# A change to a kernel

A Trainium2 kernel in raw Bass. Each change is traced through the code before it is run; then its result is given, and at the end why.

## The inputs

From the reference program:

~~~python
kernel_name = 'mk_xattn_ffn_d1_seqx_r8_f5a9f1'
~~~

The reference program's inputs, by name, type and shape:

~~~text
x: float32 [16, 256, 128]
ctx_1024: float32 [16, 64, 128]
L0_xattn_Wk: float32 [128, 128]
L0_xattn_Wv: float32 [128, 128]
L0_xattn_bv: float32 [128]
L0_xattn_Wq: float32 [128, 128]
L0_xattn_bq: float32 [128]
L0_xattn_Wo: float32 [128, 128]
L0_xattn_bo: float32 [128]
L0_ffn_Wr: float32 [128, 8]
L0_ffn_br: float32 [8]
L0_ffn_W1: float32 [8, 128, 512]
L0_ffn_b1: float32 [8, 512]
L0_ffn_g1: float32 [8, 512]
L0_ffn_be1: float32 [8, 512]
L0_ffn_W2: float32 [8, 512, 128]
L0_ffn_b2: float32 [8, 128]
L0_ffn_g2: float32 [8, 128]
L0_ffn_be2: float32 [8, 128]
~~~

## The kernel

This version passes the check below. Parts that the changes do not touch are left out, as marked.

~~~python
import concourse.bass as bass
import numpy as np
from concourse import mybir
from contextlib import ExitStack
F32, F16, BF16, U32, I32 = (mybir.dt.float32, mybir.dt.float16, mybir.dt.bfloat16, mybir.dt.uint32,
                            mybir.dt.int32)
ALU = mybir.AluOpType
ACT = mybir.ActivationFunctionType
AX = mybir.AxisListType
class Count:
    def __init__(self, sem):
        self.sem, self.n = sem, 0
# ... lines 13 to 15 left out
def build(nc, A, out):
    P = 128
    B, S, D = A["x"].shape
    KEYS = A["ctx_1024"].shape[1]
    TOKENS = B * S
    TILES = TOKENS // P
    E, _, F = A["L0_ffn_W1"].shape
    K = 2
    FC = F // P
    GT = 4
    GROUPS = TILES // GT
# ... lines 27 to 29 left out
    REGION = TOKENS + P
    SLOT_TILES = K * TOKENS // P + E - 1
    SPARE = E - 1
    TRASH = (E + SPARE) * P
    PACK = 8
    PACKS = -(-SLOT_TILES // PACK)
    AHEAD = GROUPS // 2
    WHOLE = -(-(AHEAD * GT * K * P - E * (P - 1)) // P) // PACK * PACK
# ... lines 38 to 48 left out
    with ctx:
        def sb(name, shape, dt=F32):
            return ctx.enter_context(nc.sbuf_tensor(name, shape, dt))
        def signal(name):
            return ctx.enter_context(nc.semaphore(name))
        bank = [ctx.enter_context(nc.psum_tensor(f"bank{i}", [P, 512], F32)) for i in range(8)]
        slots = nc.dram_tensor("slot_rows", (E * REGION + SPARE * P, ROW), F16).ap()
        slot_words = slots.bitcast(U32)
# ... lines 57 to 73 left out
        zero_rows = sb("zero_rows", [P, E + SPARE, ROW], F16)
# ... lines 75 to 103 left out
        sdT = [sb(f"sdT{n}", [c, P]) for n, c in enumerate((FIRST, TILES - FIRST))]
# ... lines 105 to 119 left out
        w2_rows = sb("w2_rows", [2, E * D])
        c2 = sb("c2", [P, E * D])
        w1_last = [t[:, n * F:(n + 1) * F] for t in (w2_mean, c2) for n in range(E * D // F)] + [
            t[:, 0:E * P].bitcast(F32) for t in w2l]
        g2 = sb("g2", [P, E * D])
        be2_diag = sb("be2_diag", [2 * GT * E, GT * D])
        ss = sb("ss", [P, 2 * FC + 1])
        gmax = sb("gmax", [P, 1])
        bound = sb("bound", [P, 2])
        top_exp = sb("top_exp", [P, 2])
        half_exp = sb("half_exp", [P, 2], U32)
        sc_exp = sb("sc_exp", [P, 2], U32)
        sc = sb("sc", [P, 2])
        squared = sb("squared", [P, 2])
        epsS = sb("epsS", [P, 2])
        st1a = sb("st1a", [P, TILES, 6])
        apart, apart2, within = (sb(name, [P, TILES]) for name in ("apart", "apart2", "within"))
        st = sb("st", [P, GT, 6])
        mv = sb("mv", [P, GT, 2])
        ve1, y1, yy1, vyy1, z1, rstd1, nrstd1, dev1 = (sb(name, [P, TILES]) for name in (
            "ve1", "y1", "yy1", "vyy1", "z1", "rstd1", "nrstd1", "dev1"))
        ve2, y2, yy2, vyy2, z2, rstd2, nmr2 = (sb(name, [P, GT]) for name in (
            "ve2", "y2", "yy2", "vyy2", "z2", "rstd2", "nmr2"))
        guess0 = sb("guess0", [P, 1])
        xT = [sb(f"xT{n}", [P, GT * P]) for n in range(2)]
        smax = sb("smax", [P, GT])
        nmax = sb("nmax", [P, GT])
        ex = sb("ex", [P, GT, KEYS])
        prob = sb("prob", [P, GT, KEYS])
        psum_ = sb("psum_", [P, GT])
        rsum = sb("rsum", [P, GT])
        pT = sb("pT", [P, 2, P])
        xt = sb("xt", [P, GT, D])
        lg0 = sb("lg0", [P, GT, E])
        lg = sb("lg", [P, GT, E])
        top = sb("top", [P, TILES, 8])
        topi = sb("topi", [P, GT, 8], U32)
        oh = sb("oh", [P, GROUPS, K, GT, E])
        mask = [sb(f"mask{n}", [P, GT * E], BF16) for n in range(2)]
        pick = sb("pick", [P, K, GT * E])
        pos = sb("pos", [P, 2, K, GT], U32)
        pay = [sb(f"pay{n}", [P, K, GT, ROW], F16) for n in range(2)]
        gd = sb("gd", [P, TILES])
        ge_ = sb("ge_", [P, TILES])
        gs = sb("gs", [P, TILES])
        gate = sb("gate", [P, K, TILES])
        shares = sb("shares", [P, K, GROUPS, GT, E])
        partsT = zero_rows[:, :, :].rearrange("p n r -> p (n r)")[0:2 * GT * E, 0:GROUPS * P].bitcast(F32)
        cnti = sb("cnti", [P, (LEVELS - 1) * E], I32)
        nti = sb("nti", [P, (LEVELS - 1) * E], I32)
        level = sb("level", [P, (LEVELS + 1) * E])
        of_two = sb("of_two", [P, (LEVELS + 1) * E - 1])
        of_four = sb("of_four", [P, (LEVELS + 1) * E - 3])
        whole = level[:, E:2 * E]
        ntri = sb("ntri", [P, E, E])
        ends_at = sb("ends_at", [P, RUNS])
        steps = sb("steps", [P, 2, RUNS])
        ended = sb("ended", [P, RUNS])
        added = sb("added", [P, 2, RUNS])
        place = sb("place", [P, 2, 2])
        row_tab = sb("row_tab", [1, SLOT_TILES], U32)
        packed = sb("packed", [1, PACKS], U32)
        tail = sb("tail", [1, E], U32)
        NX = 11
# ... lines 184 to 189 stand in the diff
        vo_all = vo[:, :, :].rearrange("p c d -> p (c d)")
        squares = vo_all[:, 0:2 * P + 1]
        s2, vv = ([sb(f"{name}_{n}", [P, 1]) for n in range(4)] for name in ("s2", "vv"))
        sd, rs = ([sb(f"{name}_{n}", [P, 2]) for n in range(4)] for name in ("sd", "rs"))
        u, ur = ([cxT[:, n * D:(n + 1) * D] for n in range(at, at + 3)] for at in (0, 3))
        rg = [sb(f"rg_{n}", [P, 1]) for n in range(4)]
        st2 = [sb(f"st2_{n}", [P, 6]) for n in range(4)]
        mv2 = [sb(f"mv2_{n}", [P, 2]) for n in range(4)]
        w_ = [cx[:, n, :] for n in range(3)]
        z = [vo_all[:, n * D:(n + 1) * D] for n in range(3, 3 + NZ)] + [cx[:, n, :] for n in range(3, 3 + NW - NZ)]
        w2_flat = w2f[:, :, :].rearrange("p c d -> p (c d)")
        HG = GROUPS // 2
        ya = [t[:, n * GT * D:(n + 1) * GT * D].rearrange("p (i d) -> p i d", i=GT)
              for t in (w1f, w2_flat) for n in range(GROUPS)]
        ya = [ya[K * g:K * g + K] for g in range(GROUPS)]
        H = E // 2
        WK, WQ, WV, WO = (w4[:, q, :] for q in range(4))
        psX, psH, psY = bank[0:2], bank[2:5], bank[5:8]
        N_TAB = PACKS * PACK
        REGION_TILES = REGION // P
        def flat(name):
            return A[name].rearrange("e f -> (e f)")
        def row1(name):
            return A[name].rearrange("(o n) -> o n", o=1)
        def repeat(row, n):
            return row.rearrange("p (a d) -> p a d", a=1).to_broadcast([1, n, row.shape[1]])
        def cols(t, e_):
            return t[:, e_ * F:(e_ + 1) * F]
        def by_expert(t):
            return t[:, :].rearrange("p (e f) -> p e f", f=WS)[:, :, 0:P]
        def unit(t, n):
            return by_expert(t[n % FC])[:, n // FC * H:(n // FC + 1) * H, :]
        def unit_in(t, n):
            return t.rearrange("p (e c f) -> p e c f", e=E, c=FC)[:, n // FC * H:(n // FC + 1) * H, n % FC, :]
        def of_chunk(t, c):
            return t.rearrange("p (e c f) -> p e c f", e=E, c=FC)[:, :, c, :]
        LAG1, LAG2 = 2, 4
        def sd1(j):
            return sd[(j + LAG1) % 4][:, 0:1]
        def rs1(j):
            return rs[(j + LAG1) % 4][:, 0:1]
        def sd2(j):
            return sd[(j + LAG2) % 4][:, 1:2]
        def rs2(j):
            return rs[(j + LAG2) % 4][:, 1:2]
        def rooted(p):
            return p - LAG1 + 1
        def hi_all(j):
            return hl[j % 3][:, :, 0, :]
        def lo_all(j):
            return hl[j % 3][:, :, 1, :]
        SHARE_AT = 16
        offsets_at = {SHARE_AT + 4 + 2 * g: g for g in range(2)}
        def offset_bank(g):
            if g < 2:
                return psX[g]
            return psH[(SLOT_TILES - 5 + g) % 3] if g < 5 else psY[(SLOT_TILES - 8 + g) % 3]
        def group_done(g):
            return (max(g + 1, AHEAD) * GT * K * P + E * (P - 1)) // P
        def place_bank(n):
            return bank[0] if n == 0 else bank[4]
        def half(t, h):
            return t[:, h * H * D:(h + 1) * H * D]
        def attn(b, q):
            return bank[3 + b][:, q * (D + E):(q + 1) * (D + E)]
        def group(t, g):
            return t[:, g * GT:(g + 1) * GT, :]
        def by_place(i):
            return i % 2 * 2 + i // 2
        def per_key(t):
            return t.rearrange("p (i a) -> p i a", a=1).to_broadcast([P, GT, KEYS])
        base = bank[5][:, 64:64 + GT * E]
        rows_by = bank[5][:, 128:128 + (LEVELS - 1) * E]
        def pairs(t):
            return t.rearrange("p (b q) d -> p b q d", q=2)
        def as_row(ap, n):
            return ap.rearrange("p (a e) -> p a e", a=1).to_broadcast([ap.shape[0], n, ap.shape[1]])
        ld_wkq, ld_wv, ld_wo, ld_bq, ld_bvo, ld_br, ld_b1, ld_gb, ld_b2, ld_g2, ld_be2 = (
# ... lines 268 to 274 stand in the diff
            "ones_ready", "ident_ready", "zeros_ready", "constants"))
        PE_SETUP = ("wr_mean", "wkq", "ctxT0", "key_col", "wo", "keys0", "key_bias0", "ctxT1", "sdT0", "wvo",
                    "values0", "key_bias1", "keys1", "gains", "sdT1", "values1", "values2")
        ACT_SETUP = ("ctxT0", "key_col", "wo", "keys0", "key_bias0", "sdT0", "ctxT1", "wvo", "vb", "values0",
                     "key_bias1", "keys1", "sdT1", "values1", "values2")
        p_setup, c_setup, c_exp, c_wrc, c_wkq, s_var1, s_guess1, s_sd, s_sel = (signal(n) for n in (
            "pe_setup", "act_setup", "exp_loaded", "wr_centred", "wkq_centred", "var1_eps", "rstd1_guess", "sd1",
            "bias_rows"))
        def from_pe(eng, step):
            eng.wait_ge(p_setup, PE_SETUP.index(step) + 1)
        def from_act(eng, step):
            eng.wait_ge(c_setup, ACT_SETUP.index(step) + 1)
        def ends(sem, order, step, done, ins):
            assert order[len(done)] == step
            done.append(step)
            ins.then_inc(sem, 1)
        q_wkq = signal("chain_wkq")
        p_xT, s_xT, p_score, s_smax, s_prob, s_norm, p_pT, s_pT, p_attn, s_var, s_x2, s_guess2, s_xt, s_hi, s_lo, \
            s_mask, p_rank, s_pos, p_base = (signal(n) for n in (
                "pe_xT", "xT", "pe_score", "nmax", "exp", "normed", "pe_pT", "pT", "pe_attn", "var2", "x2",
                "rstd2_guess", "xt", "pay_hi", "pay_lo", "mask", "pe_rank", "pos", "pe_base"))
        s_copy = [signal(f"pay_copy{n}") for n in range(2)]
        s_sc = [signal(f"scatter{n}") for n in range(2)]
        q_stat, q_root1, q_root2, q_max, q_sum, q_top, q_pos, q_scale, q_tab, q_gate = (signal(n) for n in (
            "chain_stat", "chain_root1", "chain_root2", "chain_max", "chain_sum", "chain_top", "chain_pos",
            "chain_scale", "chain_tables", "chain_gate"))
        s_diff, s_gexp, s_gated, s_gate = (signal(n) for n in ("gate_diff", "gate_exp", "gates_in_rows", "gates"))
        s_diag, s_share, p_share, s_shareT, p_off = (signal(n) for n in (
            "be2_diag", "shares", "pe_shares", "sharesT", "pe_offsets"))
        s_gm, s_ss, s_ss3, p_tot, s_tot, s_scale, s_w1x = (signal(n) for n in (
            "gains", "square_sums", "gain_square", "pe_totals", "totals", "scale", "w1_less_last"))
        p_rows, s_rows_, st_sums, ld_off, s_c2, p_low, s_low = (signal(n) for n in (
            "pe_w2_rows", "w2_rows", "w2_sums", "ld_offset", "c2", "pe_low", "low_copied"))
        ld_mean = [signal(f"ld_mean{h}") for h in range(2)]
        s_w2c, s_w2h, s_w2l, s_w1h, s_w1l = (signal(n) for n in (
            "w2_centred", "w2_hi", "w2_lo", "w1_hi", "w1_lo"))
        s_tail, s_zero = signal("tails"), signal("zeroed")
        s_place, p_place, s_tab = (signal(n) for n in ("places", "pe_places", "tables"))
        p_h, s_rh, s_rl, p_y, s_hsum, s_s2, s_vv, s_std1, s_u, s_ur, s_st2, s_ag2, s_std2, s_w, \
            s_rs, s_z = (signal(n) for n in (
                "pe_h", "r_hi", "r_lo", "pe_y", "sum", "square_diag", "var1", "std1",
                "affine", "relu2", "stats2", "aggr2", "std2", "gained", "rstd", "z"))
        s_row = [signal(f"rows{n}") for n in range(NX)]
        s_ans = [signal(f"answer{n}") for n in range(NZ)]
        s_rg = signal("gate_over_sd")
        s_word = [signal(f"words{n}") for n in range(NS)]
        s_backs = [signal(f"back{n}") for n in range(3)]
        s_back_last = signal("back_last_second")
        s_back = [s_backs[max(g - GROUPS + 3, 0)] for g in range(GROUPS)]
        q_res, s_res, s_out = (signal(n) for n in ("chain_result", "result", "stored"))
        def scattered(n):
# ... lines 326 to 331 stand in the diff
                  6: {10: (12,), 11: (13,), 12: (14,), 13: (15,), 21: (16, 17, 18, 19)},
                  7: {1: (20,), 2: (21,), 3: (22,), 4: (23,), 5: (24,), 6: (25,), 7: (26,), 8: (27,), 10: (28,), 11: (29,),
                      12: (30,), 13: (31,)}}
        UP_LO = {7: {14: (3,)}, 8: {4: (4,), 6: (5,), 8: (6,), 10: (7,)}}
        DOWN_SQUARES = {1: (0, 1), 2: (2, 3)}
        UP_SQUARES_MID, UP_SQUARES = {4: (1,)}, {3: (0,), 4: (2, 3)}
        UP_HI = {5: (0, 1, 2), 6: (3, 4, 5, 6)}
        DOWN_HI = {7: (1, 2, 3)}
        UP_BY_PE, DOWN_BY_PE = 3, 4
        FIRST_BY_PE = (2, 3, 4)
        block = ctx.enter_context(nc.Block())
        def pack_regs(eng, first, last):
            regs = [eng.alloc_register(f"pack{q}") for q in range(first, last)]
            eng.load(regs, packed[0:1, first:last])
            return [eng.snap(r, min_val=0, max_val=P * ((1 << (BITS * PACK)) - 1)) for r in regs]
        def column(eng, reg, j):
            return eng.snap((reg >> (BITS * (j % PACK))) & ((E - 1) * P), min_val=0, max_val=(E - 1) * P)
        @block.sync
        def sync(eng):
            for h in range(2):
                tiles = slice(h * CTX_TILES // 2, (h + 1) * CTX_TILES // 2)
                eng.dma_start(cx[:, tiles, :], ctx_in[:, tiles, :]).then_inc(ld_ctx[h], 16)
            eng.dma_start(bcol[:, 0:1], A["L0_xattn_bq"].rearrange("(p o) -> p o", o=1)).then_inc(ld_bq, 16)
            def tokens(g):
                eng.dma_start(x[:, g * GT:(g + 1) * GT, :].rearrange("p (b q) d -> p b (q d)", q=2),
                              x_in[:, 2 * g:2 * g + 2, :]).then_inc(ld_x[g], 16)
            for g in range(GROUPS):
                tokens(g)
            eng.dma_start(gb[0:NB, :], flat("L0_ffn_g1").rearrange("(c p) -> c p", p=P)).then_inc(ld_gb, 16)
            eng.dma_start(gb[NB:2 * NB, :], flat("L0_ffn_be1").rearrange("(c p) -> c p", p=P)).then_inc(ld_gb, 16)
            for h in range(2):
                eng.dma_start(w1f[:, h * H * F:(h + 1) * H * F].rearrange("p (e f) -> p e f", e=H),
                              A["L0_ffn_W1"][h * H:(h + 1) * H].rearrange("e d f -> d e f")).then_inc(ld_w1[h], 16)
            for h in range(2):
                eng.dma_start(w2f[:, h * H * FC:(h + 1) * H * FC, :],
                              A["L0_ffn_W2"][h * H:(h + 1) * H].rearrange("e (c p) d -> p (e c) d", p=P)
                              ).then_inc(ld_w2[h], 16)
            for e_ in range(E):
                eng.dma_start(w1_last[e_], A["L0_ffn_W1"][e_, D - 1:D, :].to_broadcast([P, F])
                              ).then_inc(ld_w1[e_ // H], 16)
            eng.dma_start(b2row[:, :], flat("L0_ffn_b2").rearrange("(o n) -> o n", o=1)).then_inc(ld_b2, 16)
            eng.wait_ge(s_diag, 1)
            for n in range(2):
                for i in range(GT):
                    row = (n * GT + i) * E
                    eng.dma_start(be2_diag[row:row + E, i * D:(i + 1) * D], A["L0_ffn_be2"]).then_inc(ld_be2, 16)
            def rows_of(regs, table, first, least, most):
                n = min(len(regs), table.shape[1] - first)
# ... lines 380 to 395 stand in the diff
                    eng.wait_ge(s_tab, 1)
                    for n in range(2):
                        eng.wait_ge(s_sc[n], scattered(AHEAD - 2 + n))
                    for j in range(NX):
                        tile_rows(j)
                eng.wait_ge(s_lo, g + 1)
                eng.dma_start(pay[g % 2][:, 1, :, 0:2 * D], pay[g % 2][:, 0, :, 0:2 * D]).then_inc(s_copy[g % 2], 16)
                if g in (3, 4):
                    h = g - 3
                    eng.wait_ge(s_rows_, h + 1)
                    eng.dma_start(half(w2_sums, h), half(w2_rows, h)).then_inc(st_sums, 16)
                    eng.wait_ge(st_sums, 16 * (h + 1))
                    eng.dma_start(half(w2_mean, h), half(w2_sums[0:1, :], h).to_broadcast([P, H * D])
                                  ).then_inc(ld_mean[h], 16)
                    eng.dma_start(half(c2, h), half(w2_sums[1:2, :], h).to_broadcast([P, H * D])).then_inc(ld_off, 16)
                if g > 0:
                    continue
                for h in range(2):
                    eng.wait_ge(ld_w1[h], 16 * (1 + H))
                eng.dma_start(w1f[D - 1:D, :], flat("L0_ffn_b1").rearrange("(o n) -> o n", o=1)).then_inc(ld_b1, 16)
                eng.wait_ge(s_const, 1)
                eng.dma_start(slots[E * REGION:, :].rearrange("(n p) r -> p n r", p=P), zero_rows[:, E:, :]
                              ).then_inc(s_zero, 16)
                eng.dma_start(g2[:, :], flat("L0_ffn_g2").rearrange("(o n) -> o n", o=1).to_broadcast([P, E * D])
                              ).then_inc(ld_g2, 16)
            def answers_back(g):
                done = min(group_done(g), SLOT_TILES)
                for j in range(done - NZ, done):
                    eng.wait_ge(s_ans[j % NZ], answered(j))
                for k in range(K):
                    eng.dma_start(ya[g][k].rearrange("p (b q) d -> p b (q d)", q=2), ans_v[k, g]).then_inc(
                        s_back_last if g == GROUPS - 1 and k else s_back[g], 16)
            back_at = {}
            for g in range(GROUPS - 2):
                back_at[min(max(max(back_at, default=0) + 2, group_done(g) + NX + 8), SLOT_TILES - 1)] = g
            for j in range(NX, SLOT_TILES):
                if j == NX:
                    eng.wait_ge(s_tail, 1)
                    tails = rows_of(regs[0:E] if NX // E % 2 else regs[E:], tail[:, :], 0, 0, (E - 1) * REGION + TOKENS)
                    for e_ in range(E):
                        eng.dma_start(slots[bass.ds(tails[e_], P), :], zero_rows[:, e_, :]).then_inc(s_zero, 16)
                if j == WHOLE:
                    eng.wait_ge(s_zero, 16 * (E + 1))
                    for n in range(2):
# ... lines 440 to 447 stand in the diff
                eng.wait_ge(s_res, GROUPS + b)
                eng.dma_start(out_v[:, 2 * GROUPS - 2 + b:2 * GROUPS - 1 + b, :, :],
                              pairs(ya[GROUPS - 1][1])[:, b:b + 1, :, :]).then_inc(s_out, 16)
            eng.wait_ge(s_out, 16 * (GROUPS + 1))
        @block.gpsimd
        def gpsimd(eng):
            eng.memset(ones[:, :], 1.0).then_inc(s_ones, 1)
            eng.wait_ge(s_ones, 1)
            eng.affine_select(out=ident[:, :], in_=ones[:, :], compare_op=ALU.is_equal, fill=0.0, base=0,
                              pattern=[[-1, P]], channel_multiplier=1).then_inc(s_ident, 1)
            eng.memset(ones16[:, :], 1.0)
            eng.memset(onesb[:, :], 1.0)
            eng.memset(guess0[:, :], 0.5 * LN2 * (BIAS - 0.043)).then_inc(s_ones, 1)
            for n in range(2):
                eng.memset(second[:, n:n + 1], float(n))
            eng.memset(be2_diag[:, :], 0.0).then_inc(s_diag, 1)
            eng.memset(zero_rows[:, :, :], 0.0).then_inc(s_zeros, 1)
            for n in range(2):
                eng.memset(pay[n][:, 0, :, D - 1:D], 1.0)
                eng.memset(pay[n][:, 0, :, 2 * D - 1:2 * D], 0.0)
            for n in range(4):
                eng.memset(sd[n][:, :], 1.0)
            for c in range(FC):
                eng.memset(w2h[c][:, :].rearrange("p (e f) -> p e f", f=WS)[:, :, P:], 1.0)
            eng.iota(iota_e[:, :, :], [[0, GT], [1, E]], base=0, channel_multiplier=0,
                     allow_small_or_imprecise_dtypes=True)
            eng.iota(home_row[:, :, :, :], [[TOKENS, K], [S, B], [1, 2]], base=TRASH, channel_multiplier=2)
            eng.iota(slot_at[:, :], [[P, N_TAB]], base=0, channel_multiplier=0, allow_small_or_imprecise_dtypes=True)
            eng.iota(slot_col[:, :], [[WHOLE, 2]], base=0, channel_multiplier=1, allow_small_or_imprecise_dtypes=True)
            eng.memset(level[:, 0:E], 0.0)
            for n in range(LEVELS):
                last = n == LEVELS - 1
                eng.memset(region_step[:, n * E:(n + 1) * E - 1], float(REGION_TILES))
                eng.memset(region_step[:, (n + 1) * E - 1:(n + 1) * E], float(-REGION_TILES * (E - 1)))
                eng.memset(steps[:, 1, n * E:(n + 1) * E - 1], 1.0)
                eng.memset(steps[:, 1, (n + 1) * E - 1:(n + 1) * E], 0.0 if last else float(1 - E))
            for n in range(2):
                eng.memset(top_exp[:, n:n + 1], float(BIAS + SC_TOP[n]))
            for k in range(PACK):
                eng.memset(digits[:, :, k:k + 1], float(P << (BITS * k)))
            eng.iota(region0[:, :], [[REGION, E]], base=0, channel_multiplier=0, allow_small_or_imprecise_dtypes=True)
            eng.memset(twos[:, :], 2.0).then_inc(s_ones, 1)
            eng.wait_ge(s_ones, 3)
            eng.affine_select(out=ident16[:, :], in_=ones16[:, :], compare_op=ALU.is_equal, fill=0.0, base=0,
                              pattern=[[-1, P]], channel_multiplier=1)
            for n in range(2):
                eng.affine_select(out=square_mask[n][:, 1:P + 1], in_=ones[:, :], compare_op=ALU.is_equal, fill=0.0,
                                  base=0, pattern=[[-1, P]], channel_multiplier=1)
                eng.affine_select(out=square_mask[n][:, P + 1:], in_=twos[:, :], compare_op=ALU.is_equal, fill=0.0,
                                  base=0, pattern=[[-1, P]], channel_multiplier=1)
            eng.wait_ge(s_zeros, 1)
            eng.iota(zero_rows[:, :, 2 * D:].bitcast(U32)[:, :, 0], [[P, E + SPARE]], base=0, channel_multiplier=1)
            eng.affine_select(out=below[:, :], in_=onesb[:, :], compare_op=ALU.is_gt, fill=0.0, base=0,
                              pattern=[[1, P]], channel_multiplier=-1)
            eng.affine_select(out=not_below[:, :], in_=onesb[:, :], compare_op=ALU.is_ge, fill=0.0, base=0,
                              pattern=[[-1, P]], channel_multiplier=1)
            eng.affine_select(out=digits[:, :, :], in_=digits[:, :, :], compare_op=ALU.is_equal, fill=0.0, base=0,
                              pattern=[[-PACK, D_PACKS], [-1, PACK]], channel_multiplier=1)
            eng.affine_select(out=tri[:, :, :], in_=ones[:, 0:E * E].rearrange("p (a b) -> p a b", a=E),
                              compare_op=ALU.is_ge, fill=0.0, base=0, pattern=[[1, E], [-1, E]],
                              channel_multiplier=0).then_inc(s_const, 1)
            for n in range(2):
                c, first = (FIRST, 0) if n == 0 else (TILES - FIRST, FIRST)
                from_act(eng, f"key_bias{n}")
                for b in range(c // 2):
                    of_tile = kb[0:c, first // 2 + b:first // 2 + b + 1, :].to_broadcast([c, 2, KEYS])
                    t = eng.affine_select(out=kb_tile[n][:, 2 * b:2 * b + 2, :], in_=of_tile, compare_op=ALU.is_equal,
                                          fill=0.0, base=-2 * b, pattern=[[-1, 2], [0, KEYS]], channel_multiplier=1)
                t.then_inc(s_sel, 1)
            def payload_out(g, k, i):
                if i == 0 and k == 0:
                    eng.wait_ge(s_pos, g + 1)
                    eng.wait_ge(s_lo, g + 1)
                    eng.wait_ge(s_gated, g + 1)
                if i == 0 and k == 1:
                    eng.wait_ge(s_copy[g % 2], 16 * (g // 2 + 1))
                eng.indirect_dma_start(
                    slot_words, bass.IndirectOffsetOnAxis(ap=pos[:, g % 2, k, i:i + 1], axis=0),
                    pay[g % 2][:, k, i, :].bitcast(U32), None).then_inc(s_sc[g % 2], 16)
            for g in range(GROUPS):
                for k in range(K):
                    for i in range(GT):
                        if g < GROUPS - 1 or k == 0:
                            payload_out(g, k, i)
            def answer(j):
                eng.wait_ge(s_z, j + 1)
                if j + NZ >= SLOT_TILES:
                    eng.wait_ge(s_ans[j % NZ], answered(j - NZ))
                eng.indirect_dma_start(
                    answers, bass.IndirectOffsetOnAxis(ap=words_of[:, j % NW, 0:1], axis=0),
                    z[j % NW], None).then_inc(s_ans[j % NZ], 16)
            regs = [eng.alloc_register(f"word_row{n}") for n in range(2 * E)]
            rows = []
            def words(j):
                if j == 0:
                    eng.wait_ge(s_tab, 1)
                    for n in range(2):
                        eng.wait_ge(s_sc[n], scattered(AHEAD - 2 + n))
                if j == WHOLE:
                    eng.wait_ge(s_tab, 2)
                    eng.wait_ge(s_zero, 16 * (E + 1))
                    for n in range(2):
                        eng.wait_ge(s_sc[n], scattered(GROUPS - 2 + n))
                if j % E == 0:
                    half_regs = regs[j // E % 2 * E:(j // E % 2 + 1) * E]
                    table = row_tab[0:1, 0:WHOLE] if j < WHOLE else row_tab[0:1, :]
                    n = min(E, table.shape[1] - j)
                    eng.load(half_regs[0:n], table[:, j:j + n])
                    rows[:] = [eng.snap(r, min_val=0, max_val=E * REGION + (SPARE - 1) * P) for r in half_regs[0:n]]
                if j >= NW:
                    eng.wait_ge(s_ans[(j - NW) % NZ], answered(j - NW))
                eng.dma_start(words_of[:, j % NW, :], slot_words[bass.ds(rows[j % E], P), D:]).then_inc(s_word[j % NS], 16)
            for j in range(LEAD):
                words(j)
# ... lines 562 to 568 stand in the diff
        @block.tensor
        def tensor(eng):
            def mm(dst, lhsT, rhs, start=True, stop=True):
                return eng.matmul(dst, lhsT, rhs, start=start, stop=stop)
            def mm_beside(dst, lhsT, rhs, start=False):
                return eng.matmul(dst, lhsT, rhs, start=start, stop=False, skip_group_check=True)
            done = []
            def ctxT(h):
                eng.wait_ge(ld_ctx[h], 16)
                for c in range(4):
                    t = eng.transpose(bank[2 + h][:, c * P:(c + 1) * P], cx[:, h * 4 + c, :], ident[:, :])
                ends(p_setup, PE_SETUP, f"ctxT{h}", done, t)
            def keys(h):
                from_act(eng, "vb" if h else "ctxT0")
                to = bank[7 if h else 4][:, :]
                ends(p_setup, PE_SETUP, f"keys{h}", done, mm(to, wkq[:, :], cxT[:, h * 512:(h + 1) * 512]))
            def key_bias(h):
                from_act(eng, "ctxT1" if h else "key_col")
                ends(p_setup, PE_SETUP, f"key_bias{h}", done,
                     mm(bank[5][0:TILES, :], kb_col[:, :], cxT[:, h * 512:(h + 1) * 512]))
            def sd_rows(n):
                eng.wait_ge(s_sd, n + 1)
                tiles = slice(0, FIRST) if n == 0 else slice(FIRST, TILES)
                if n == 0:
                    from_act(eng, "ctxT0")
                c = tiles.stop - tiles.start
                ends(p_setup, PE_SETUP, f"sdT{n}", done,
                     eng.transpose(bank[2][0:c, 256:256 + P], dev1[:, tiles], ident[:, :]))
            def values(v):
                tiles = range(3 * v, min(3 * v + 3, CTX_TILES))
                from_act(eng, ("vb", "keys1", "values1")[v])
                if v == 2:
                    eng.wait_ge(s_tot, 1)
                to = bank[7 if v == 1 else 6][:, 0:len(tiles) * (D + E)]
                mm(to, ones[0:1, :], repeat(vb_row[:, :], len(tiles)), stop=False)
                for c, n in enumerate(tiles):
                    t = mm(to[:, c * (D + E):(c + 1) * (D + E)], cxT[:, n * P:(n + 1) * P], wvo[:, :], False,
                           n == tiles[-1])
                ends(p_setup, PE_SETUP, f"values{v}", done, t)
            def xT_(g):
                eng.wait_ge(ld_x[g], 16)
                for i in range(GT):
                    t = eng.transpose(bank[0][:, i * P:(i + 1) * P], x[:, g * GT + i, :], ident[:, :])
                t.then_inc(p_xT, 1)
            def score_bias(g):
                n, first = (0, 0) if g * GT < FIRST else (1, FIRST)
                if g in (0, FIRST // GT):
                    eng.wait_ge(s_sel, n + 1)
                    from_act(eng, f"sdT{n}")
                mm(bank[1][:, 0:GT * KEYS], sdT[n][:, :],
                   kb_tile[n][:, g * GT - first:(g + 1) * GT - first, :].rearrange("p i k -> p (i k)"), stop=False)
            def score_of(g, tiles):
                eng.wait_ge(s_xT, g + 1)
                for i in tiles:
                    b = 2 * g + i // 2
                    t = mm(bank[1][:, i * KEYS:(i + 1) * KEYS], xT[g % 2][:, i * P:(i + 1) * P],
                           kq[:, b * KEYS:(b + 1) * KEYS], False, i == GT - 1)
                if GT - 1 in tiles:
                    t.then_inc(p_score, 1)
            def skip(g):
                if g >= 1:
                    eng.wait_ge(s_x2, g)
                for i in range(GT):
                    mm_beside(attn(i // 2, i % 2), xT[g % 2][:, i * P:(i + 1) * P], ident_wr[:, :], i % 2 == 0)
# ... lines 633 to 641 left out
            def attend(g):
                eng.wait_ge(s_pT, g + 1)
                for i in range(GT):
                    b, q = i // 2, i % 2
                    rows = slice(b * KEYS, (b + 1) * KEYS)
                    t = mm_beside(attn(b, q), pT[rows, q, :], vo[rows, g, :])
# ... lines 648 to 859 left out
            def chunk(t, j, c, n=P):
                return t[c][:, bass.ds(off[j], n)]
# ... lines 862 to 875 left out
            def offset_sums(g):
# ... lines 877 to 879 left out
                elif 2 <= g < 5:
                    eng.wait_ge(s_rl, SLOT_TILES - 4 + g)
                elif g >= 5:
                    eng.wait_ge(s_u, SLOT_TILES - 7 + g)
# ... lines 884 to 902 left out
            for p in range(SLOT_TILES):
                down_hi(p)
                if p + 2 < SLOT_TILES:
                    addresses(p + 2)
                if p + 2 < SLOT_TILES:
# ... lines 908 to 916 left out
        def scalar(eng):
# ... lines 918 to 1056 left out
                    w_rows_copy(1)
                if n < GROUPS - 1:
                    xT_copy(n + 1)
                for c in UP_SQUARES_MID.get(n, ()):
                    square_sum(0, w1f[:, :], w1l, c)
                if 2 < n < GROUPS:
                    pT_copy(n)
                xt_(n - 1)
                if n == 2:
                    pT_copy(2)
                pay_hi(n - 1)
                gate_exp(n - 1)
                if n == 1:
                    pT_copy(1)
                if n < GROUPS:
                    x2_copy(n)
                if n == 1:
                    sd_rows(1)
                if n == 4:
                    w_rows_copy(0)
                if n == 1:
                    eng.wait_ge(ld_w2[0], 16)
                    eng.wait_ge(ld_w2[1], 16)
                for c in DOWN_SQUARES.get(n, ()):
                    square_sum(1, w2_flat, w1h, c)
                if n == min(UP_SQUARES):
                    eng.wait_ge(ld_b1, 16)
                    eng.wait_ge(s_w1x, E)
                for c in UP_SQUARES.get(n, ()):
                    square_sum(0, w1f[:, :], w1l, c)
                if n == min(UP_HI):
                    eng.wait_ge(s_scale, 1)
                    scaled_ident()
                if n == 7:
                    w_up_low(0)
                    c2_scaled()
                for e_ in UP_HI.get(n, ()):
                    w_up(e_)
                for e_ in DOWN_HI.get(n, ()):
                    w_down(e_)
            def share_copy():
                eng.wait_ge(p_share, 1)
                eng.wait_ge(s_zero, 16 * (E + 1))
                copy(partsT, psX[0][0:2 * GT * E, :]).then_inc(s_shareT, 1)
            def relu1(j):
                eng.wait_ge(p_h, j + 1)
                eng.activation(hi_all(j), psH[j % 3][:, :].rearrange("p (c n) -> p c n", c=FC), ACT.Relu
                               ).then_inc(s_rh, 1)
            def sum_(j):
                eng.wait_ge(p_y, j + 1)
                eng.activation(square_mask[j % 2][:, 0:1], psY[j % 3][:, D:D + 1], ACT.Copy, scale=-1.0 / F
                               ).then_inc(s_hsum, 1)
            def clipped(j):
                eng.wait_ge(s_s2, j + 1)
                eng.activation(vv[j % 4][:, :], s2[j % 4][:, :], ACT.Relu).then_inc(s_vv, 1)
            def std1(j):
                eng.wait_ge(s_vv, j + 1)
                eng.activation(sd1(j), vv[j % 4][:, :], ACT.Sqrt, bias=epsS[:, 0:1], scale=1.0 / F
                               ).then_inc(s_std1, 1)
            def relu2(j):
                eng.wait_ge(s_u, j + 1)
                eng.activation(ur[j % 3], u[j % 3], ACT.Relu).then_inc(s_ur, 1)
            def std2(j):
                eng.wait_ge(s_ag2, j + 1)
# ... lines 1121 to 1127 stand in the diff
                eng.wait_ge(s_rg, j + 1)
                eng.activation(z[j % NW], w_[j % 3], ACT.Copy, scale=rg[j % 4][:, :]).then_inc(s_z, 1)
            w_down_low(0)
            w_down(4)
            w_down_low(1)
            w_down(5)
            w_down(6)
            w_down(7)
            w_down_low(2)
            w_down_low(3)
            relu1(0)
            relu1(1)
            eng.activation(y1[:, 0:1], ones[:, 0:1], ACT.Sqrt)
            for p in range(SLOT_TILES + LAG2):
                if 0 < p and p + 1 < SLOT_TILES:
                    relu1(p + 1)
                if 0 <= p - 5 < SLOT_TILES - 4:
                    scaled(p - 5)
                if 0 <= p - 4 < SLOT_TILES:
                    gate_share(p - 4)
                if 0 <= p - 2 < SLOT_TILES:
                    relu2(p - 2)
                if 0 <= p - 3 < SLOT_TILES:
                    std2(p - 3)
                if 0 <= p - 1 < SLOT_TILES:
                    clipped(p - 1)
                if p < SLOT_TILES:
                    sum_(p)
                if p - 4 >= SLOT_TILES - 4:
                    scaled(p - 4)
                if 0 <= p - 1 < SLOT_TILES:
                    std1(p - 1)
                if p == SHARE_AT + 1:
                    share_copy()
            for g in range(GROUPS - 1):
                eng.wait_ge(s_res, g + 1)
                eng.dma_start(out_v[:, 2 * g:2 * g + 2, :, :], pairs(ya[g][1])).then_inc(s_out, 16)
        @block.vector
        def vector(eng):
            stat, root1, root2, smx, sums, tops, poss, scl, tabs, gat = (Count(q) for q in (
                q_stat, q_root1, q_root2, q_max, q_sum, q_top, q_pos, q_scale, q_tab, q_gate))
            def wkq_centred():
                wkq_ = Count(q_wkq)
                from_pe(eng, "wr_mean")
                eng.scalar_tensor_tensor(out=ident_wr[:, D:], in0=bank[6][:, 256:256 + E], scalar=-1.0 / D, in1=wr[:, :],
                                         op0=ALU.mult, op1=ALU.add).then_inc(c_wrc, 1)
                from_pe(eng, "wkq")
                wkq_.up(eng.bn_stats(wkq_st[:, :], bank[0][:, 0:D]))
                eng.wait_ge(wkq_.sem, wkq_.n)
                wkq_.up(eng.bn_aggr(wkq_mv[:, :], wkq_st[:, :]))
                eng.wait_ge(wkq_.sem, wkq_.n)
                eng.tensor_scalar(wkq[:, :], bank[0][:, 0:D], wkq_mv[:, 0:1], SCALE, ALU.subtract, ALU.mult
                                  ).then_inc(c_wkq, 1)
            def stats1(g):
                eng.wait_ge(ld_x[g], 16)
                for i in range(GT):
                    n = g * GT + i
                    t = eng.bn_stats(st1a[:, n, :], x[:, n, :])
                stat.up(t)
            def newton(k, v, y_, yy, vyy, z, r):
                a = y_ if k < 3 else z
                if k % 3 == 0:
                    return eng.tensor_tensor(yy, a, a, ALU.mult)
# ... lines 1191 to 1385 left out
            def words(n):
                first, last = ((0, WHOLE), (WHOLE, SLOT_TILES))[n]
# ... lines 1388 to 1557 left out
            def columns(j):
                off[j] = column(eng, regs[j // PACK], j)
                for t in (c2, g2):
                    eng.lower_ap(t[:, bass.ds(off[j], D)])
            def affine(j):
                eng.wait_ge(s_rs, rooted(j + LAG1))
                eng.scalar_tensor_tensor(out=u[j % 3], in0=psY[j % 3][:, 0:D], scalar=rs1(j),
                                         in1=c2[:, bass.ds(off[j], D)], op0=ALU.mult, op1=ALU.add).then_inc(s_u, 1)
# ... lines 1566 to 1571 left out
            def gained(j):
                eng.wait_ge(s_ag2, j + 1)
                if j + LAG2 - 1 >= SLOT_TILES:
                    eng.wait_ge(s_z, j - 2)
                eng.scalar_tensor_tensor(out=w_[j % 3], in0=ur[j % 3], scalar=mv2[j % 4][:, 0:1],
                                         in1=g2[:, bass.ds(off[j], D)], op0=ALU.subtract, op1=ALU.mult).then_inc(s_w, 1)
            def roots(p):
                if p - LAG1 < SLOT_TILES:
# ... lines 1580 to 1583 left out
            for p in range(SLOT_TILES + LAG2):
                if p < SLOT_TILES:
# ... lines 1586 to 1592 left out
                if 0 <= p - 2 < SLOT_TILES:
# ... lines 1594 to 1596 left out
                if 0 <= p - 3 < SLOT_TILES:
                    bstats2(p - 3)
                if 0 <= p - 2 < SLOT_TILES:
                    affine(p - 2)
                if 0 <= p - 3 < SLOT_TILES:
                    aggr2(p - 3)
                if 0 <= p - 1 < SLOT_TILES:
                    square_sums(p - 1)
                if 0 <= p - 3 < SLOT_TILES:
# ... lines 1606 to 1665 left out
~~~

## The check

Each version is built for the chip and then run in the instruction-level simulator with its race detector on. The run must end, and the outputs must be finite and agree with the reference within bounds. A version can fail by a data race, a semaphore race, a deadlock, NaN or inf, wrong values, a read of memory that it has not written, or a refusal by the build. The simulator fills memory that was never written with NaN and refuses most reads of bytes that still belong to an earlier tile.

## Change 1, to the kernel above

~~~diff
--- before.py
+++ after.py
@@ -184,6 +184,7 @@
         NZ = 5
         xsT = [kb_room[:, n * P:(n + 1) * P].bitcast(F16).rearrange("p (h t) -> p h t", h=2) for n in range(NX)]
         NW, NS, LEAD = 2 * NZ, 8, 2
+        LATE, BEHIND = SLOT_TILES - 17, 8
         words_of = sb("words_of", [P, NW, 2], U32)
         hl = [kq[:, n * F:(n + 1) * F].bitcast(F16) for n in range(2)] + [sb("hl2", [P, 2 * F], F16)[:, :]]
         hl = [t.rearrange("p (c n t) -> p c n t", c=FC, n=2) for t in hl]
@@ -268,7 +269,7 @@
             signal("ld_" + n) for n in (
                 "wkq", "wv", "wo", "bq", "bvo", "br", "b1", "gb", "b2", "g2", "be2"))
         ld_ctx = [signal(f"ld_ctx{h}") for h in range(2)]
-        ld_x = [signal(f"ld_x{g}") for g in range(GROUPS)]
+        ld_x = [signal(f"ld_x{g}_late_words{g}") for g in range(GROUPS)]
         ld_w1 = [signal(f"ld_w1_{h}") for h in range(2)]
         ld_w2 = [signal(f"ld_w2_{h}") for h in range(2)]
         s_ones, s_ident, s_zeros, s_const = (signal(n) for n in (
@@ -326,6 +327,11 @@
             return 16 * K * GT * (n // 2 + 1)
         def answered(j):
             return 16 * (j // NZ + 1)
+        def words_landed(eng, j):
+            if j < LATE:
+                eng.wait_ge(s_word[j % NS], 16 * (j // NS + 1))
+            else:
+                eng.wait_ge(ld_x[(j - LATE) % GROUPS], 16 * ((j - LATE) // GROUPS + 2))
         LESS_LAST = {2: {2: (0,), 16: (1,), 17: (2,), 21: (3,)}, 3: {3: (4,), 5: (5,), 7: (6,), 9: (7,)}}
         CENTRE = {5: {10: (0,), 11: (1,), 12: (2,), 13: (3,), 14: (4,), 15: (5,), 17: (6,), 18: (7,), 19: (8,), 20: (9,),
                       21: (10, 11)},
@@ -380,16 +386,23 @@
                 eng.load(regs[0:n], table[0:1, first:first + n])
                 return [eng.snap(r, min_val=least, max_val=most) for r in regs[0:n]]
             regs = [eng.alloc_register(f"row{n}") for n in range(2 * E)]
-            rows = []
+            place_of = {}
             def tile_rows(j):
                 if j >= NX:
                     eng.wait_ge(p_h, j - NX + 1)
                 if j % E == 0:
                     half_regs = regs[j // E % 2 * E:(j // E % 2 + 1) * E]
                     table = row_tab[:, 0:WHOLE] if j < WHOLE else row_tab[:, :]
-                    rows[:] = rows_of(half_regs, table, j, 0, E * REGION + (SPARE - 1) * P)
-                here = bass.ds(rows[j % E], P)
+                    rows = rows_of(half_regs, table, j, 0, E * REGION + (SPARE - 1) * P)
+                    place_of.update({j + n: row for n, row in enumerate(rows)})
+                here = bass.ds(place_of[j], P)
                 eng.dma_start_transpose(xsT[j % NX], slots[here, 0:2 * D]).then_inc(s_row[j % NX], 16)
+            def late_words(j):
+                eng.wait_ge(s_ans[(j - NW) % NZ], answered(j - NW))
+                if j >= LATE + GROUPS:
+                    eng.wait_ge(s_rg, j - GROUPS + 1)
+                eng.dma_start(words_of[:, j % NW, :], slot_words[bass.ds(place_of[j], P), D:]
+                              ).then_inc(ld_x[(j - LATE) % GROUPS], 16)
             for g in range(GROUPS):
                 if g == GROUPS - 1:
                     eng.wait_ge(p_score, GROUPS)
@@ -440,8 +453,12 @@
                         eng.wait_ge(s_sc[n], scattered(GROUPS - 2 + n))
                     eng.wait_ge(s_tab, 2)
                 tile_rows(j)
+                if j - BEHIND >= LATE:
+                    late_words(j - BEHIND)
                 if j in back_at:
                     answers_back(back_at[j])
+            for j in range(SLOT_TILES - BEHIND, SLOT_TILES):
+                late_words(j)
             for g in range(GROUPS - 2, GROUPS):
                 answers_back(g)
             for b in range(2):
@@ -562,7 +579,7 @@
             for p in range(SLOT_TILES + 4):
                 if 0 <= p - 4 < SLOT_TILES:
                     answer(p - 4)
-                if p + LEAD < SLOT_TILES:
+                if p + LEAD < LATE:
                     words(p + LEAD)
                 if p % 3 == 2 and p // 3 < GT:
                     payload_out(GROUPS - 1, 1, p // 3)
@@ -1121,7 +1138,7 @@
                 eng.activation(sd2(j), mv2[j % 4][:, 1:2], ACT.Sqrt, bias=epsS[:, 1:2]).then_inc(s_std2, 1)
             def gate_share(j):
                 eng.wait_ge(s_rs, rooted(j + LAG2))
-                eng.wait_ge(s_word[j % NS], 16 * (j // NS + 1))
+                words_landed(eng, j)
                 eng.activation(rg[j % 4][:, :], rs2(j), ACT.Copy, scale=words_of[:, j % NW, 1:2].bitcast(F32)
                                ).then_inc(s_rg, 1)
             def scaled(j):
~~~

### Trace

1. The diff, hunk by hunk.
 - `LATE, BEHIND = SLOT_TILES - 17, 8`: new index constants.
 - `ld_x` semaphores are renamed; the count stays `GROUPS`.
 - `words_landed` is added: `s_word` before `LATE`, `ld_x` from it on.
 - On sync, `rows` becomes `place_of`; `late_words(j)` is added, touching `words_of`, `slot_words`, `s_ans`, `s_rg`, `ld_x`.
 - In the sync tile loop, `late_words(j - BEHIND)` is added, with a tail loop for the last eight.
 - On gpsimd, `words(p + LEAD)` now stops at `LATE`.
 - On scalar, `gate_share` calls `words_landed`.

2. Sizes. The dictionaries and `offset_bank` fit `GROUPS` = 8, so `TILES` = 32, `TOKENS` = 4096. With `E` = 8, `SLOT_TILES` = 64 + 7 = 71, `WHOLE` = 24, `LATE` = 54. `NX` = 11, `NZ` = 5, `NW` = 10, `NS` = 8. E is inferred from the printed shape of `L0_ffn_W1`. Tiles 54 to 70 move to sync.

3. Is each `ld_x` count right? `tokens(g)` gives 16. Tiles 54 to 61 raise semaphores 0 to 7 to 32, 62 to 69 raise them to 48, and 70 raises `ld_x[0]` to 64. `words_landed` asks for `16 * ((j - LATE) // GROUPS + 2)`: 32 at 54, 48 at 62, 64 at 70. The values agree.

4. Can a second late increment meet an older `ld_x` wait? Tile 62 waits `s_rg` ≥ 55, which `gate_share(54)` gives after its wait for 32. Tile 70 waits for 63, given by `gate_share(62)`. The printed old waits for 16 are in `xT_` and `stats1`, which precede routing and hence every answer; the first late increment follows a completed answer. This reuse closes.

5. Are the row registers alive? Tiles 48 to 55 use half 0, 56 to 63 half 1, 64 to 70 half 0. Sync at j = 62 issues `late_words(54)`, at 63 `late_words(55)`, and only then does `tile_rows(64)` reload half 0. Neither half is reloaded afterwards, so tail tiles 63 to 70 keep their values. `place_of[j]` is filled before each use. Source rows are covered by the sync waits at `j == WHOLE` on `s_zero`, `s_sc` and `s_tab`.

6. Can sync deadlock? At j = 62, `tile_rows(62)` needs `p_h` ≥ 52, then `late_words(54)` needs answer 44, whose rows and words were loaded earlier. At j = 70, `late_words(62)` needs `gate_share(54)`, whose words were issued at j = 62. `back_at` works out as 58, 60, 62, 64, 66, 70; the call at 70 asks for answers 50 to 54, with words 54 already issued. The tail needs only earlier tiles. No cycle appears.

7. Is `words_of` protected? Slot j % 10 was last read by `gate_share(j-10)` and by the offsets of `answer(j-10)`. `late_words` begins `eng.wait_ge(s_ans[(j - NW) % NZ], answered(j - NW))`, and that answer follows `scaled(j-10)`. The protection holds only if that wait means what its count says, which needs the increments of `s_ans` examined.

8. What did the removed gpsimd `words(j)` carry? Its line `eng.wait_ge(s_ans[(j - NW) % NZ], answered(j - NW))` also held back gpsimd's later instructions. In trip p, `answer(p - 4)` precedes `words(p + 2)`. Formerly `words(54)` at p = 52 waited for answer 44, and `answer(49)` was issued at p = 53. Answers 44 and 49 both use `s_ans[4]`, so this wait kept the second from starting before the first had landed. The same pairing ran up to `words(70)`, which held answer 60 before answer 65.

9. Is that order supplied elsewhere for answers 49 to 65? The printed guard in `answer` is:
`if j + NZ >= SLOT_TILES: eng.wait_ge(s_ans[j % NZ], answered(j - NZ))`
It starts at j = 66, exactly where the old `words` stopped helping, and the diff leaves it there. The last gpsimd `words` is now 53 at p = 51; it covers answer 43 before answer 48. Nothing on gpsimd covers 44 before 49.

10. Could an indirect path do so? `answer(49)` waits `s_z` ≥ 50. `scaled(49)` follows `s_rg`, hence `words(49)`, which waited for answer 39 only. For late tiles, `late_words(j)` likewise carries answer j-10 into `s_z`, not answer j-5. Sync's transposes run ahead: tile 62 is issued before `late_words(54)`, so its wait for answer 44 cannot gate tile 49. `answers_back(4)` asks for answers 42 to 46, but only at j = 66 on sync, again after tile 49's rows. No printed route closes the gap.

11. Does the shared queue order the two answers? Both are indirect DMAs issued from GpSimd. The Trainium skill's DMA page says DMAs are not ordered by sharing an engine or queue, and that two DMAs in flight on one semaphore can let a count pass before the earlier has landed. So queue order gives nothing.

12. Numbers at the first bad wait. `late_words(54)` waits `s_ans[4]` ≥ 16 * (44 // 5 + 1) = 144. Answer 44 takes 128 to 144, answer 49 takes 144 to 160. With both possibly in flight, some of 49's sixteen increments can stand in for 44's missing ones. Sync is now a separate waiter with no order between its wait and `answer(49)`'s increments. The next tiles repeat this on the other four semaphores. As a consequence, `scaled(58)` into `z[8]`, for one, could come while answer 48 still reads it.

13. The remaining hunks: `gate_share` for j < 54 uses the unchanged `s_word` counts. The new DMA is an SBUF destination from DRAM issued by sync with matching dtype, so no cast or transpose is involved.

14. Weighing: counts, registers and progress hold. The fault left is the dropped gpsimd ordering between answers five apart on one `s_ans` semaphore, present in the dependency structure on every schedule, even where timing leaves the values correct. The stale-buffer hazard follows only from that wait being satisfied wrongly. The forecast is a semaphore race on `s_ans`, first around answers 44 and 49.

Verdict before the run: it fails with a semaphore race (chance of passing: 11 in 100).

### Result

The version failed with a semaphore race.

~~~text
SemaphoreRace: Pool (I-2023) increments semaphore 238:answer4 from 144 to 160 and is not ordered after SP (I-11994)'s wait for it >= 144, which can be met by Pool (I-1971) (incremented it to 144) and also by this update: on hardware the wait may pass after either.
~~~

## Trying a fix

Steps 8 and 9 found it: on `answer4`, Pool I-1971 is answer 44 reaching 144, Pool I-2023 answer 49 reaching 160, and SP I-11994 likely the wait in `late_words(54)`. Answers 49 to 65 need the landing wait; moving the existing guard's start supplies all of them.

~~~diff
--- before.py
+++ after.py
@@ -549,5 +549,5 @@
             def answer(j):
                 eng.wait_ge(s_z, j + 1)
-                if j + NZ >= SLOT_TILES:
+                if j + NZ >= LATE:
                     eng.wait_ge(s_ans[j % NZ], answered(j - NZ))
                 eng.indirect_dma_start(
~~~

Each answer from 49 on now waits for the answer five earlier, so its increment follows those counted by every sync wait on that semaphore. The last gpsimd `words`, 53, still covers answer 48. The wait names an answer already issued on gpsimd, so no cycle arises. What remains is a second race hidden by the first, perhaps on the reused `ld_x` or at `words_of`; the trace's steps 4 and 7 make that unlikely. Chance of passing: 89 in 100.

The patched version passed the check.

The run confirms that the wait restored from answer 49 on removes the race; the patched version was not run on a chip. It cures the fault: gpsimd again holds each of answers 49 to 65 until the one five earlier has landed. What it gives up is the overlap of two answers on one semaphore, which the kernel before the change did not have either. Keeping the wait of `words` in the gpsimd loop for tiles 54 to 70 would restore the same order; that was not run.

## Why change 1 failed

The rule behind the message: an increment that a wait did not count must be ordered after that wait, or after the increments that it counted. Before the change the wait inside gpsimd's `words` gave the second order up to answer 65, and the guard in `answer` gave it from 66. A chip could be harmed: the order within one ring says nothing of the other DMA engines, so some may have posted their increments for answer 49 while another has not yet read its share of `z[4]` for answer 44. The wait for 144 can then pass, and with the same gap between answers 48 and 53 `scaled(58)` may overwrite `z[8]` too early; this was not run.

The trace in hindsight. The forecast before the first run was right. Steps 8 and 9 decided it: the removed gpsimd wait, and a guard that begins at 66. Step 12's values 144 and 160 are those of the message. Step 2 inferred `E` = 8, and those values agree with the indices built on it. Step 4 relied on left-out calls of `xT_` and `stats1` for their place before routing. The patched version keeps the renamed `ld_x` counts, the register reuse and the sync order and passes, so in the simulator the doubts of steps 3 to 6 are settled.

To carry over. When DMA issues move from one queue to another, list the waits that leave with them. For each semaphore shared by successive DMAs, check that every increment which a wait does not count is still ordered after that wait, or after the increments that it counts, whichever queue supplies the order.
